# A change to a kernel

A Trainium2 kernel in raw Bass. Each change is traced through the code before it is run; then its result is given, and at the end why.

## The inputs

From the reference program:

~~~python
kernel_name = 'mk_metaformer_d1_conv_nchw256_r2_adef15'
~~~

The reference program's inputs, by name, type and shape:

~~~text
x: float32 [16, 128, 32, 32]
L0_conv_W_qkv: float32 [384, 128]
L0_conv_W_out: float32 [128, 128]
L0_conv_b_out: float32 [128]
L0_conv_g_norm: float32 [128]
L0_conv_g_out: float32 [128]
L0_ffn_gate_w: float32 [128, 8]
L0_ffn_gate_b: float32 [8]
L0_ffn_W1: float32 [8, 128, 256]
L0_ffn_b1: float32 [8, 256]
L0_ffn_W2: float32 [8, 256, 128]
L0_ffn_b2: float32 [8, 128]
~~~

## The kernel

This version passes the check below. Parts that the changes do not touch are left out, as marked.

~~~python
from contextlib import ExitStack
import concourse.bass as bass
from concourse import mybir
ALU = mybir.AluOpType
ACT = mybir.ActivationFunctionType
X_AXIS = mybir.AxisListType.X
F32 = mybir.dt.float32
F32R = mybir.dt.float32r
P = 128
BATCH, CH, TOK = 16, 128, 1024
TILES = TOK // P
HALF = TOK // 2
HT = HALF // P
HEADS, HEAD_DIM = 4, 32
EXPERTS, HIDDEN = 8, 256
# ... lines 16 to 40 stand in the diff
        self.index = pair * 2 + parity
    def plus(self, n):
        return Image(self.pair + (self.parity + n) // 2, (self.parity + n) % 2)
def wait(eng, sem, value):
    if not isinstance(value, int) or value > 0:
        eng.wait_ge(sem, value)
def build(nc, x, w_qkv, w_out, b_out, g_norm, g_out, gate_w, gate_b, w1, b1, w2, b2, out):
# ... lines 48 to 52 left out
    with ExitStack() as ctx:
        def sb(name, shape, dt=F32):
            return ctx.enter_context(nc.sbuf_tensor(name, shape, dt))
        def sem(name):
            return ctx.enter_context(nc.semaphore(name))
        hidden_ps = ctx.enter_context(nc.psum_tensor("hidden_ps", [P, HB, HALF], F32))
        y_ps = ctx.enter_context(nc.psum_tensor("y_ps", [P, 2, HALF], F32))
        ab = ctx.enter_context(nc.psum_tensor("ab", [P, 2, HALF], F32))
# ... lines 61 to 68 left out
        g_out_bc = sb("g_out_bc", [P, P])
        b_out_bc = sb("b_out_bc", [P, P])
        gate_b_bc = sb("gate_b_bc", [P, EXPERTS])
        gate_w_sb = sb("gate_w_sb", [P, EXPERTS])
        w_mean = sb("w_mean", [P, 3])
# ... lines 74 to 76 left out
        wqkv_h = sb("wqkv_h", [P, 3 * P], F32R)
        wqkv_l = sb("wqkv_l", [P, 3 * P], F32R)
        w_out_t = sb("w_out_t", [P, P])
        b1_t = sb("b1_t", [P, EXPERTS * KT])
# ... lines 81 to 86 left out
        xh = sb("xh", [P, TOK], F32R)
        xl = sb("xl", [P, TOK], F32R)
        x_tok = sb("x_tok", [P, 2, TILES, CH])
        bn1 = sb("bn1", [P, TILES, 6])
        st1 = sb("st1", [P, 5, TILES])
        r1 = sb("r1", [P, TILES])
        qkv = sb("qkv", [P, TILES, 3 * P])
        q_stat = sb("q_stat", [P, 3, TILES * HEADS])
        k_part = sb("k_part", [P, P])
        k_max = sb("k_max", [P, 1])
# ... lines 97 to 99 left out
        mix = sb("mix", [P, 2, P])
        q_ch = sb("q_ch", [P, 2, TOK])
        square = sb("square", [P, 2, HALF])
        ss = sb("ss", [P, 2, TILES])
        r_rms = sb("r_rms", [P, TILES])
        x1_tok = sb("x1_tok", [P, TILES, CH])
        bn2 = sb("bn2", [P, TILES, 6])
        st2 = sb("st2", [P, 6, TILES])
        r2 = sb("r2", [P, TILES])
        xf_tok = sb("xf_tok", [P, TILES, CH])
        x1_ch = sb("x1_ch", [P, 2, TOK])
        xf_ch = sb("xf_ch", [P, TOK])
        xfh = sb("xfh", [P, 2, TOK], F32R)
        xfl = sb("xfl", [P, 2, TOK], F32R)
        gate = sb("gate", [P, 6, TILES, EXPERTS])
        gate_stat = sb("gate_stat", [P, 7, TILES])
# ... lines 116 to 122 stand in the diff
        wqkv_c = cw[:, 0, 1, 0:3 * P].rearrange("p (j c) -> p j c", j=3)
        w1_raw = cw[:, 1, 0:4, :].rearrange("p a n -> p (a n)")
        w2_raw = cw[:, 1, 4:8, :].rearrange("p a n -> p (a n)")
        s_load_qkv, s_load_small, s_load_experts = sem("load_qkv"), sem("load_small"), sem("load_experts")
        s_const, s_ident = sem("const_done"), sem("ident_done")
        s_wqkv, s_wtr, s_wready = sem("wqkv_centered"), sem("weights_transposed"), sem("weights_ready")
        s_wsplit = sem("expert_weights_split")
        s_x_in = [sem("x_in0"), sem("x_in1")]
        s_x_split = sem("x_split")
        s_x_tr = sem("x_transposed")
        s_x_tok = sem("x_tok_done")
        s_st1 = sem("stats1_step")
        s_r1 = sem("r1_done")
        s_qkv_mm, s_qkv = sem("qkv_product"), sem("qkv_scaled")
        s_q_max, s_k_part = sem("q_max"), sem("k_part_max")
        s_q_sub, s_k_sub = sem("q_shifted"), sem("k_shifted")
        s_kt_mm, s_k_max, s_kb_mm = sem("k_max_transposed"), sem("k_max_step"), sem("k_max_spread")
        s_exp = sem("exp_done")
        s_q_sum, s_q_norm = sem("q_sum_step"), sem("q_normalised")
        s_c_mm, s_ctx, s_m_mm, s_mix = sem("context"), sem("context_step"), sem("mix_product"), sem("mix_done")
        s_q_tr, s_q_ch = sem("q_transposed"), sem("q_ch_done")
        s_fin, s_square, s_ss = sem("attention_out"), sem("square_done"), sem("square_sum")
        s_rms, s_y, s_x1 = sem("rms_step"), sem("normed_out"), sem("x1_done")
        s_st2, s_r2, s_xf = sem("stats2_step"), sem("r2_done"), sem("xf_done")
        s_o_tr, s_x1_ch = sem("x1_transposed"), sem("x1_ch_done")
        s_g_tr, s_xf_ch = sem("xf_transposed"), sem("xf_ch_done")
        s_xf_split = sem("xf_split")
# ... lines 150 to 156 stand in the diff
        WREADY = 7
        POOL_CONSTS = 4 + EXPERTS
        CREDIT, STORE_CREDIT = 4, 16
        READ_OUT = {"F0": (s_y, 2, 1), "F1": (s_y, 2, 2), "X0": (s_x_tok, 2, 1), "X1": (s_x_tok, 2, 2),
                    "O0": (s_x1_ch, 2, 1), "O1": (s_x1_ch, 2, 2), "G0": (s_xf_ch, 2, 1), "G1": (s_xf_ch, 2, 2),
                    "L": (s_gate, GATE, 1), "KT": (s_k_max, 2, 1), "KB": (s_k_sub, 1, 1), "W": (s_cw_rows, 1, 1),
# ... lines 163 to 178 stand in the diff
            with eng.Fori(0, BATCH // 2 - 1) as pair:
                for parity in range(2):
                    b = Image(pair, parity)
# ... lines 182 to 186 left out
        def _(sp):
# ... lines 188 to 316 left out
        def _(act):
            act.dma_start(w_out_raw[:, :], w_out).then_inc(s_load_small, 16)
            act.dma_start(b1_raw[:, :], b1.rearrange("e (k p) -> (e k) p", p=P)).then_inc(s_load_small, 16)
            act.dma_start(b2_raw[:, :], b2).then_inc(s_load_small, 16)
            act.dma_start(g_out_bc[:, :], g_out.partition_broadcast(P)).then_inc(s_load_small, 16)
# ... lines 322 to 397 stand in the diff
            for i in range(HEADS):
                rows = slice(i * HEAD_DIM, (i + 1) * HEAD_DIM)
                for j in range(HEADS):
                    dve.memset(head_mask[rows, j * HEAD_DIM:(j + 1) * HEAD_DIM],
                               float(HEAD_DIM) ** -0.5 if i == j else 0.0)
            dve.memset(cw_tok[:, 1, :, :], 0.0)
            dve.memset(w_mean[:, 0:1], 0.0).then_inc(s_weighted, CREDIT)
            dve.wait_ge(s_weighted, CREDIT)
            dve.wait_ge(s_const, POOL_CONSTS)
            dve.wait_ge(s_ident, 2)
            dve.wait_ge(s_load_qkv, 32)
            dve.tensor_tensor(wqkv_c, wqkv_raw, g_norm_bc[:, :].unsqueeze(1).broadcast_to((P, 3, P)),
                              ALU.mult).then_inc(s_wqkv, 1)
            dve.wait_ge(s_wqkv, 1)
            dve.tensor_reduce(w_mean[:, :], wqkv_c, X_AXIS, ALU.add).then_inc(s_wqkv, 1)
            dve.wait_ge(s_wqkv, 2)
            dve.tensor_scalar(w_mean[:, :], w_mean[:, :], 1.0 / CH, None, ALU.mult).then_inc(s_wqkv, 1)
# ... lines 415 to 429 left out
            def split_experts():
# ... lines 431 to 434 left out
                dve.wait_ge(s_wsplit, 2)
                dve.tensor_tensor(w1l[:, :, :].rearrange("p e n -> p (e n)"), w1_raw, w1f.bitcast(F32),
                                  ALU.subtract).then_inc(s_wsplit, 1)
# ... lines 438 to 445 stand in the diff
                h, e = u // EXPERTS, u % EXPERTS
                if e % 4 == 0:
                    dve.wait_ge(s_cw_in[h][e // 4], b.index * 16 + 16)
                dve.wait_ge(s_added, b.index * UNITS + u + 1 - WB + CREDIT)
                dve.wait_ge(s_down, b.index * UNITS + u + 1)
# ... lines 451 to 513 stand in the diff
                    dve.wait_ge(s_st2, base + k)
                mean_e, m2_e, mean_o, m2_o = (bn2[:, :, k] for k in (1, 2, 4, 5))
                then(dve.tensor_tensor(st2[:, 0, :], mean_e, mean_o, ALU.subtract), 2)
                then(dve.tensor_tensor(st2[:, 4, :], mean_e, mean_o, ALU.add), 3)
                then(dve.tensor_tensor(st2[:, 1, :], m2_e, m2_o, ALU.add), 4)
                dve.tensor_scalar(st2[:, 5, :], st2[:, 4, :], 0.5, None, ALU.mult)
                dve.tensor_scalar(st2[:, 1, :], st2[:, 1, :], 1.0 / CH, LN_T_EPS, ALU.mult, ALU.add).then_inc(s_st2, 1)
                then(dve.scalar_tensor_tensor(out=st2[:, 2, :], in0=st2[:, 0, :], scalar=0.25, in1=st2[:, 0, :],
                                              op0=ALU.mult, op1=ALU.mult), 6)
                dve.tensor_tensor(st2[:, 3, :], st2[:, 1, :], st2[:, 2, :], ALU.add).then_inc(s_st2, 1)
            def stats1(base):
                def then(ins, k):
                    ins.then_inc(s_st1, 1)
                    dve.wait_ge(s_st1, base + k)
                mean_e, m2_e, mean_o, m2_o = (bn1[:, :, k] for k in (1, 2, 4, 5))
                dve.tensor_tensor(st1[:, 0, :], mean_e, mean_o, ALU.subtract)
                then(dve.tensor_tensor(st1[:, 1, :], m2_e, m2_o, ALU.add), 2)
                dve.tensor_scalar(st1[:, 3, :], st1[:, 1, :], 1.0 / CH, RMS_EPS * LN_C_EPS / CH, ALU.mult, ALU.add)
                then(dve.scalar_tensor_tensor(out=st1[:, 2, :], in0=st1[:, 0, :], scalar=0.25, in1=st1[:, 0, :],
# ... lines 533 to 575 stand in the diff
                    dve.wait_ge(s_x_tok, n * 2 + h + 1)
                    if h == 0:
# ... lines 578 to 603 stand in the diff
                if s == DVE_SLOT["k_max"]:
                    dve.wait_ge(s_kt_mm, n + 1)
                    dve.tensor_reduce(k_max[:, :], ab[:, BANK_OF["KT"], 0:P], X_AXIS, ALU.max).then_inc(s_k_max, 1)
                    dve.wait_ge(s_k_max, n * 2 + 1)
                    dve.tensor_scalar(k_diag[:, :], ident[:, :], k_max[:, 0:1], None, ALU.mult).then_inc(s_k_max, 1)
# ... lines 609 to 611 left out
                    dve.tensor_tensor(k, k, ab[:, BANK_OF["KB"], 0:P].unsqueeze(1).broadcast_to((P, TILES, P)),
                                      ALU.subtract).then_inc(s_k_sub, 1)
                if s == DVE_SLOT["q_sum"]:
# ... lines 615 to 619 left out
                    dve.reciprocal(q_stat[:, 2, :], q_stat[:, 1, :]).then_inc(s_q_sum, 1)
                if s == DVE_SLOT["ctx"]:
                    dve.wait_ge(s_c_mm, n + 1)
                    wait(dve, s_m_mm, n)
                    wait(dve, s_mix, n)
                    dve.tensor_tensor(ctx_t[:, :], ab[:, BANK_OF["C"], 0:P], head_mask[:, :], ALU.mult).then_inc(s_ctx, 1)
# ... lines 626 to 631 stand in the diff
                                             op1=ALU.add).then_inc(s_mix, 1)
            run(dve, body)
        @block.tensor
        def _(pe):
            def parts(out_ap, lhs, rhs, start, stop):
                (lh, ll), (rh, rl) = lhs, rhs
                pe.matmul(out_ap, lh, rh, start=start, stop=False)
                pe.matmul(out_ap, ll, rh, start=False, stop=False)
                return pe.matmul(out_ap, lh, rl, start=False, stop=stop)
            def up(b, s):
# ... lines 642 to 647 stand in the diff
                      (xfh[:, b.parity, cols], xfl[:, b.parity, cols]), True, True).then_inc(s_up, 1)
            def down(b, s):
                u, e, k = s // KT, s // KT % EXPERTS, s % KT
                if k == 0:
# ... lines 652 to 658 stand in the diff
            pe.wait_ge(s_ident, 2)
            pe.wait_ge(s_const, POOL_CONSTS)
            for j in range(3):
                last = pe.transpose(ab[:, 0, j * P:(j + 1) * P], wqkv_raw[:, j, :], ident[:, :])
            last.then_inc(s_wtr, 1)
            pe.wait_ge(s_load_small, 16 * 7)
            n = EXPERTS * KT
            pe.transpose(ab[:, 1, 0:P], w_out_raw[:, :], ident[:, :])
            pe.transpose(ab[:, 1, P:P + n], b1_raw[:, :], ident[0:n, 0:n])
            pe.transpose(ab[:, 1, P + n:P + n + EXPERTS], b2_raw[:, :],
# ... lines 669 to 691 stand in the diff
                                                 mix[:, a2.parity, :], start=True, stop=True)
                            last.then_inc(s_fin, 1)
                        for h in [h for h in range(2) if s == PE_SLOT[f"O{h}"]]:
                            if h == 0:
# ... lines 696 to 714 stand in the diff
                        for h in [h for h in range(2) if s == PE_SLOT[f"X{h}"]]:
                            if h == 0:
                                pe.wait_ge(s_x_in[a1.parity], a1.pair * 16 + 16)
                            turn(f"X{h}", lambda k: x_sb[:, a1.parity, (h * HT + k) * P:(h * HT + k + 1) * P],
                                 s_x_tr)
# ... lines 720 to 729 stand in the diff
                        if s == PE_SLOT["KB"]:
                            pe.wait_ge(s_k_max, n * 2 + 2)
                            pe.matmul(claim("KB")[:, 0:P], ones[:, :], k_diag[:, :], start=True,
                                      stop=True).then_inc(s_kb_mm, 1)
                        if s == PE_SLOT["C"]:
                            pe.wait_ge(s_exp, n * 2 + 2)
                            bank = claim("C")
# ... lines 737 to 739 left out
                            for t in range(TILES):
                                last = pe.matmul(bank[:, P:P + 2], qkv[:, t, P:2 * P], ones[:, 0:2],
                                                 start=t == 0, stop=t == TILES - 1)
                            last.then_inc(s_c_mm, 1)
                        if s == PE_SLOT["M"]:
                            pe.wait_ge(s_ctx, n * 2 + 1)
                            pe.matmul(claim("M")[:, 0:P], ctx_t[:, :], w_out_t[:, :], start=True,
                                      stop=True).then_inc(s_m_mm, 1)
                        for h in [h for h in range(2) if s == PE_SLOT[f"T{h}"]]:
# ... lines 749 to 760 stand in the diff
                        up(a2, s)
            run(pe, body)
# ... lines 763 to 783 left out
~~~

## The check

Each version is built for the chip and then run in the instruction-level simulator with its race detector on. The run must end, and the outputs must be finite and agree with the reference within bounds. A version can fail by a data race, a semaphore race, a deadlock, NaN or inf, wrong values, a read of memory that it has not written, or a refusal by the build. The simulator fills memory that was never written with NaN and refuses most reads of bytes that still belong to an earlier tile.

## Change 1, to the kernel above

~~~diff
--- before.py
+++ after.py
@@ -16,25 +16,28 @@
 KT = HIDDEN // P
 SLOTS = 2 * EXPERTS * KT
 UNITS = 2 * EXPERTS
-AHEAD = 3
+AHEAD = 4
+LOW_AHEAD = 3
 WB = 4
 HB = 4
+GB = 8
+PICKS = 2
 LN_C_EPS, LN_T_EPS, RMS_EPS = 1e-6, 1e-5, 1e-12
 PE_SLOT = {"F0": 0, "F1": 1, "X0": 7, "X1": 8, "O0": 9, "O1": 10, "G0": 12, "G1": 13, "Q0": 14, "Q1": 14,
            "Q2": 15, "Q3": 15, "Q4": 16, "Q5": 16, "Q6": 17, "Q7": 17, "L": 18, "KT": 20, "KB": 22, "W": 25,
-           "C": 26, "T0": 27, "M": 28, "T1": 28}
+           "C": 26, "M": 27, "T0": 28, "T1": 28}
 ACT_SLOT = {"square0": 1, "square1": 2, "x_tok0": 8, "x_tok1": 9, "x1_ch0": 10, "x1_ch1": 11, "xf_ch0": 13,
             "xf_ch1": 14, "exp": 23, "cw_rows": 26, "q_ch0": 28, "q_ch1": 29}
-DVE_SLOT = {"ss0": 2, "ss1": 3, "norm0": 5, "norm1": 6, "bn2_0": 8, "bn2_1": 9, "bn1_0": 10, "xf": 11, "bn1_1": 12,
+BANK_OF = {"F0": 0, "F1": 1, "X0": 0, "X1": 1, "O0": 0, "O1": 1, "G0": 0, "G1": 1, "Q0": 0, "Q1": 1, "Q2": 0, "Q3": 1, "Q4": 0, "Q5": 1, "Q6": 0, "Q7": 1, "L": 0, "KT": 1, "KB": 0, "W": 1, "C": 0, "M": 1, "T0": 0, "T1": 1}
+DVE_SLOT = {"ss0": 2, "ss1": 3, "norm0": 5, "norm1": 6, "bn2_0": 8, "bn2_1": 9, "stats2": 9, "bn1_0": 10, "xf0": 11, "xf1": 11, "bn1_1": 12, "stats1": 12,
             "qkv0": 14, "qkv1": 14, "qkv2": 15, "qkv3": 15, "qkv4": 16, "qkv5": 16, "qkv6": 17, "qkv7": 17,
-            "scores": 18, "q_max": 19, "k_part": 20, "k_max": 21, "k_shift": 22, "pick0": 24, "q_sum": 25,
-            "pick1": 24, "pick2": 24, "ctx": 27, "mix": 29}
+            "scores": 18, "q_max": 19, "k_part": 20, "k_max": 21, "k_shift": 22, "pick": 24, "q_sum": 25,
+            "ctx": 27, "mix": 29}
 POOL_SLOT = {"rms": 3, "x_high": 5, "x_low": 6, "x1": 7, "r2": 10, "r1": 12, "xf_high": 14, "xf_low": 15,
              "q_shift": 20, "q_norm": 25}
+STAGE_1 = ("X0", "X1", "Q0", "Q1", "Q2", "Q3", "Q4", "Q5", "Q6", "Q7", "KT", "KB", "C", "M", "T0", "T1")
 STAGE_2 = ("F0", "F1", "O0", "O1", "G0", "G1", "L", "W")
-BANK_USES = [(name, n % 2, 2 if name in STAGE_2 else 1) for n, name in enumerate(
-    sorted(PE_SLOT, key=lambda name: (PE_SLOT[name], name not in STAGE_2, list(PE_SLOT).index(name))))]
-BANK_OF = {name: bank for name, bank, _ in BANK_USES}
+BANK_ORDER = sorted(STAGE_2 + STAGE_1, key=lambda name: PE_SLOT[name])
 class Image:
     def __init__(self, pair, parity):
         self.pair, self.parity = pair, parity
@@ -116,7 +119,8 @@
         cw_tok = sb("cw_tok", [P, 2, EXPERTS, TILES])
         cw_rows = sb("cw_rows", [EXPERTS * TILES, P])
         cw = sb("cw", [P, 2, EXPERTS, HALF])
-        gh = sb("gh", [P, HB, HALF], F32R)
+        gelu = sb("gelu", [P, HB, HALF])
+        gh = sb("gh", [P, GB, HALF], F32R)
         gl = sb("gl", [P, HB, HALF], F32R)
         weighted = sb("weighted", [P, WB, HALF])
         wqkv_raw = cw[:, 0, 0, 0:3 * P].rearrange("p (j c) -> p j c", j=3)
@@ -150,7 +154,7 @@
         s_lg_mm, s_gate, s_gate_exp = sem("logits"), sem("gate_step"), sem("gate_exp")
         s_cw_mm, s_cw_rows, s_scratch = sem("cw_transposed"), sem("cw_rows_done"), sem("cw_in_dram")
         s_cw_in = [[sem(f"cw_in{h}{q}") for q in range(2)] for h in range(2)]
-        s_up, s_gelu, s_hi, s_lo = sem("up_done"), sem("gelu_done"), sem("high_done"), sem("low_done")
+        s_up, s_gelu, s_lo = sem("up_done"), sem("gelu_done"), sem("low_done")
         s_down, s_weighted, s_added = sem("down_done"), sem("weighted_done"), sem("added_done")
         s_out = [[sem(f"stored{p}{h}") for h in range(2)] for p in range(2)]
         ST1, ST2, GATE = 5, 7, 19
@@ -163,16 +167,21 @@
                     "C": (s_ctx, 2, 2), "T0": (s_q_ch, 2, 1), "M": (s_mix, 1, 1), "T1": (s_q_ch, 2, 2)}
         READ_OUT.update({f"Q{t}": (s_qkv, TILES, t + 1) for t in range(TILES)})
         def last_read_of(name, a1, a2):
-            order = [n for n, bank, _ in BANK_USES if bank == BANK_OF[name]]
-            stage = {n: st for n, _, st in BANK_USES}
-            image = {1: a1, 2: a2}
+            def stage(n):
+                return 2 if n in STAGE_2 else 1
+            order = [n for n in BANK_ORDER if BANK_OF[n] == BANK_OF[name]]
+            image = {1: None if a1 is None else a1.index, 2: None if a2 is None else a2.index}
+            before = {1: (BATCH if a1 is None else a1.index) - 1, 2: -1 if a2 is None else a2.index - 1}
             for n in reversed(order[:order.index(name)]):
-                if image[stage[n]] is not None:
+                if image[stage(n)] is not None:
                     s, per, k = READ_OUT[n]
-                    return s, image[stage[n]].index * per + k
-            s, per, k = READ_OUT[order[-1]]
-            before = (a1.index if a1 is not None else BATCH) - 1
-            return s, before * per + k
+                    return s, image[stage(n)] * per + k
+            for n in reversed(order):
+                index = before[stage(n)]
+                if not isinstance(index, int) or index >= 0:
+                    s, per, k = READ_OUT[n]
+                    return s, index * per + k
+            return None, 0
         def run(eng, body):
             body(None, Image(0, 0), None)
             body(None, Image(0, 1), Image(0, 0))
@@ -322,76 +331,76 @@
             act.dma_start(b_out_bc[:, :], b_out.partition_broadcast(P)).then_inc(s_load_small, 16)
             act.dma_start(gate_b_bc[:, :], gate_b.partition_broadcast(P)).then_inc(s_load_small, 16)
             act.dma_start(gate_w_sb[:, :], gate_w).then_inc(s_load_small, 16)
-            def gelu(b, s):
+            def gelu_high(b, s):
                 act.wait_ge(s_up, b.index * SLOTS + s + 1)
-                bank = hidden_ps[:, s % HB, :]
-                act.activation(bank, bank, ACT.Gelu, bias=b1_t[:, s % UNITS:s % UNITS + 1]).then_inc(s_gelu, 1)
-            def high(b, s):
-                act.wait_ge(s_gelu, b.index * SLOTS + s + 1)
-                act.activation(gh[:, s % HB, :], hidden_ps[:, s % HB, :], ACT.Copy).then_inc(s_hi, 1)
+                act.activation(gh[:, s % GB, :], hidden_ps[:, s % HB, :], ACT.Gelu, bias=b1_t[:, s % UNITS:s % UNITS + 1])
+            def gelu_full(b, s):
+                wait(act, s_lo, b.index * SLOTS + s + 1 - HB)
+                act.activation(gelu[:, s % HB, :], hidden_ps[:, s % HB, :], ACT.Gelu,
+                               bias=b1_t[:, s % UNITS:s % UNITS + 1]).then_inc(s_gelu, 1)
             def body(b, a1, a2):
-                for s in range(SLOTS):
-                    if a2 is not None:
-                        n = a2.index
-                        for h in [h for h in range(2) if s == ACT_SLOT[f"square{h}"]]:
-                            act.wait_ge(s_fin, n * 2 + h + 1)
-                            act.activation(square[:, h, :], ab[:, BANK_OF[f"F{h}"], :], ACT.Square).then_inc(s_square, 1)
-                        for h in [h for h in range(2) if s == ACT_SLOT[f"x1_ch{h}"]]:
-                            if h == 0:
-                                for k in range(2):
-                                    act.wait_ge(s_out[a2.parity][k], a2.pair * 16 + STORE_CREDIT)
-                            act.wait_ge(s_o_tr, n * 2 + h + 1)
-                            act.activation(x1_ch[:, a2.parity, h * HALF:(h + 1) * HALF],
-                                           ab[:, BANK_OF[f"O{h}"], :], ACT.Copy).then_inc(s_x1_ch, 1)
-                        for h in [h for h in range(2) if s == ACT_SLOT[f"xf_ch{h}"]]:
-                            act.wait_ge(s_g_tr, n * 2 + h + 1)
-                            if h == 0:
-                                wait(act, s_xf_split, n * 2)
-                                wait(act, s_lg_mm, n)
-                            act.activation(xf_ch[:, h * HALF:(h + 1) * HALF], ab[:, BANK_OF[f"G{h}"], :], ACT.Copy).then_inc(s_xf_ch, 1)
-                        if s == ACT_SLOT["exp"]:
-                            act.wait_ge(s_gate, n * GATE + 3)
-                            act.activation(gate[:, 1, :, :], gate[:, 0, :, :], ACT.Exp).then_inc(s_gate_exp, 1)
-                        if s == ACT_SLOT["cw_rows"]:
-                            wait(act, s_scratch, n * 16)
-                            act.wait_ge(s_cw_mm, n + 1)
-                            act.activation(cw_rows[:, :], ab[0:EXPERTS * TILES, BANK_OF["W"], 0:P],
-                                           ACT.Copy).then_inc(s_cw_rows, 1)
-                    if a1 is not None:
-                        n = a1.index
-                        for h in [h for h in range(2) if s == ACT_SLOT[f"x_tok{h}"]]:
-                            if h == 0:
-                                wait(act, s_x1, n - 1)
-                            act.wait_ge(s_x_tr, n * 2 + h + 1)
-                            act.activation(x_tok[:, a1.parity, h * HT:(h + 1) * HT, :].rearrange("p t c -> p (t c)"),
-                                           ab[:, BANK_OF[f"X{h}"], :], ACT.Copy).then_inc(s_x_tok, 1)
-                        if s == ACT_SLOT["exp"]:
-                            for sem_sub, j in ((s_q_sub, 0), (s_k_sub, 1)):
-                                act.wait_ge(sem_sub, n + 1)
-                                part = qkv[:, :, j * P:(j + 1) * P]
-                                act.activation(part, part, ACT.Exp).then_inc(s_exp, 1)
-                        for h in [h for h in range(2) if s == ACT_SLOT[f"q_ch{h}"]]:
-                            act.wait_ge(s_q_tr, n * 2 + h + 1)
-                            if h == 0:
-                                wait(act, s_fin, (n - 1) * 2)
-                            act.activation(q_ch[:, a1.parity, h * HALF:(h + 1) * HALF], ab[:, BANK_OF[f"T{h}"], :],
-                                           ACT.Copy).then_inc(s_q_ch, 1)
-                    if b is not None:
-                        if s + AHEAD < SLOTS:
-                            gelu(b, s + AHEAD)
-                        elif a2 is not None:
-                            gelu(a2, s + AHEAD - SLOTS)
-                        if s + AHEAD - 1 < SLOTS:
-                            high(b, s + AHEAD - 1)
-                        elif a2 is not None:
-                            high(a2, s + AHEAD - 1 - SLOTS)
+                for slot in range(SLOTS):
+                    def of_slot(part):
+                        if b is not None:
+                            if slot + AHEAD < SLOTS:
+                                part(b, slot + AHEAD)
+                            elif a2 is not None:
+                                part(a2, slot + AHEAD - SLOTS)
+                    steps(slot, a1, a2)
+                    of_slot(gelu_high)
+                    steps(slot + 0.5, a1, a2)
+                    of_slot(gelu_full)
                 if b is None and a2 is not None:
                     act.wait_ge(s_wready, WREADY)
-                    gelu(a2, 0)
-                    gelu(a2, 1)
-                    high(a2, 0)
-                    gelu(a2, 2)
-                    high(a2, 1)
+                    for s in range(AHEAD):
+                        gelu_high(a2, s)
+                        gelu_full(a2, s)
+            def steps(s, a1, a2):
+                if a2 is not None:
+                    n = a2.index
+                    for h in [h for h in range(2) if s == ACT_SLOT[f"square{h}"]]:
+                        act.wait_ge(s_fin, n * 2 + h + 1)
+                        act.activation(square[:, h, :], ab[:, BANK_OF[f"F{h}"], :], ACT.Square).then_inc(s_square, 1)
+                    for h in [h for h in range(2) if s == ACT_SLOT[f"x1_ch{h}"]]:
+                        if h == 0:
+                            for k in range(2):
+                                act.wait_ge(s_out[a2.parity][k], a2.pair * 16 + STORE_CREDIT)
+                        act.wait_ge(s_o_tr, n * 2 + h + 1)
+                        act.activation(x1_ch[:, a2.parity, h * HALF:(h + 1) * HALF],
+                                       ab[:, BANK_OF[f"O{h}"], :], ACT.Copy).then_inc(s_x1_ch, 1)
+                    for h in [h for h in range(2) if s == ACT_SLOT[f"xf_ch{h}"]]:
+                        act.wait_ge(s_g_tr, n * 2 + h + 1)
+                        if h == 0:
+                            wait(act, s_xf_split, n * 2)
+                            wait(act, s_lg_mm, n)
+                        act.activation(xf_ch[:, h * HALF:(h + 1) * HALF], ab[:, BANK_OF[f"G{h}"], :], ACT.Copy).then_inc(s_xf_ch, 1)
+                    if s == ACT_SLOT["exp"]:
+                        act.wait_ge(s_gate, n * GATE + 3)
+                        act.activation(gate[:, 1, :, :], gate[:, 0, :, :], ACT.Exp).then_inc(s_gate_exp, 1)
+                    if s == ACT_SLOT["cw_rows"]:
+                        wait(act, s_scratch, n * 16)
+                        act.wait_ge(s_cw_mm, n + 1)
+                        act.activation(cw_rows[:, :], ab[0:EXPERTS * TILES, BANK_OF["W"], 0:P],
+                                       ACT.Copy).then_inc(s_cw_rows, 1)
+                if a1 is not None:
+                    n = a1.index
+                    for h in [h for h in range(2) if s == ACT_SLOT[f"x_tok{h}"]]:
+                        if h == 0:
+                            wait(act, s_x1, n - 1)
+                        act.wait_ge(s_x_tr, n * 2 + h + 1)
+                        act.activation(x_tok[:, a1.parity, h * HT:(h + 1) * HT, :].rearrange("p t c -> p (t c)"),
+                                       ab[:, BANK_OF[f"X{h}"], :], ACT.Copy).then_inc(s_x_tok, 1)
+                    if s == ACT_SLOT["exp"]:
+                        for sem_sub, j in ((s_q_sub, 0), (s_k_sub, 1)):
+                            act.wait_ge(sem_sub, n + 1)
+                            part = qkv[:, :, j * P:(j + 1) * P]
+                            act.activation(part, part, ACT.Exp).then_inc(s_exp, 1)
+                    for h in [h for h in range(2) if s == ACT_SLOT[f"q_ch{h}"]]:
+                        act.wait_ge(s_q_tr, n * 2 + h + 1)
+                        if h == 0:
+                            wait(act, s_fin, (n - 1) * 2)
+                        act.activation(q_ch[:, a1.parity, h * HALF:(h + 1) * HALF], ab[:, BANK_OF[f"T{h}"], :],
+                                       ACT.Copy).then_inc(s_q_ch, 1)
             run(act, body)
         @block.vector
         def _(dve):
@@ -438,8 +447,8 @@
                 dve.tensor_tensor(w2l[:, :, :].rearrange("p e n -> p (e n)"), w2_raw, w2f.bitcast(F32),
                                   ALU.subtract).then_inc(s_wsplit, 1)
             def low(b, s):
-                dve.wait_ge(s_hi, b.index * SLOTS + s + 1)
-                dve.tensor_tensor(gl[:, s % HB, :], hidden_ps[:, s % HB, :], gh[:, s % HB, :].bitcast(F32),
+                dve.wait_ge(s_gelu, b.index * SLOTS + s + 1)
+                dve.tensor_tensor(gl[:, s % HB, :], gelu[:, s % HB, :], gh[:, s % GB, :].bitcast(F32),
                                   ALU.subtract).then_inc(s_lo, 1)
             def weigh(b, s):
                 u = s // KT
@@ -451,63 +460,68 @@
                 dve.scalar_tensor_tensor(out=weighted[:, u % WB, :], in0=y_ps[:, u % 2, :], scalar=b2_t[:, e:e + 1],
                                          in1=cw[:, h, e, :], op0=ALU.add, op1=ALU.mult).then_inc(s_weighted, 1)
             def body(b, a1, a2):
-                for s in range(SLOTS):
-                    if a2 is not None:
-                        n = a2.index
-                        for h in [h for h in range(2) if s == DVE_SLOT[f"ss{h}"]]:
-                            if h == 0:
-                                wait(dve, s_rms, n * 2)
-                            dve.wait_ge(s_square, n * 2 + h + 1)
-                            dve.tensor_reduce(ss[:, 0, h * HT:(h + 1) * HT],
-                                              square[:, h, :].rearrange("p (t c) -> p t c", c=CH),
-                                              X_AXIS, ALU.add).then_inc(s_ss, 1)
-                        for h in [h for h in range(2) if s == DVE_SLOT[f"norm{h}"]]:
-                            dve.wait_ge(s_rms, n * 2 + 2)
-                            if h == 0:
-                                wait(dve, s_o_tr, n * 2)
-                                wait(dve, s_xf, n)
-                            for t in range(h * HT, (h + 1) * HT):
-                                k = t - h * HT
-                                last = dve.scalar_tensor_tensor(
-                                    out=x1_tok[:, t, :], in0=ab[:, BANK_OF[f"F{h}"], k * P:(k + 1) * P], scalar=r_rms[:, t:t + 1],
-                                    in1=g_out_bc[:, :], op0=ALU.mult, op1=ALU.mult)
-                            last.then_inc(s_y, 1)
-                        for h in [h for h in range(2) if s == DVE_SLOT[f"bn2_{h}"]]:
-                            dve.wait_ge(s_x1, n + 1)
-                            if h == 0:
-                                wait(dve, s_r2, n)
-                            for t in range(h * HT, (h + 1) * HT):
-                                last = dve.bn_stats(bn2[:, t, :], x1_tok[:, t, :])
-                        if s == DVE_SLOT["bn2_1"]:
-                            base = n * ST2
-                            last.then_inc(s_st2, 1)
-                            dve.wait_ge(s_st2, base + 1)
-                            stats2(base)
-                        if s == DVE_SLOT["xf"]:
-                            dve.wait_ge(s_r2, n + 1)
-                            wait(dve, s_g_tr, n * 2)
-                            for t in range(TILES):
-                                last = dve.tensor_scalar(xf_tok[:, t, :], x1_tok[:, t, :], st2[:, 5, t:t + 1],
-                                                         r2[:, t:t + 1], ALU.subtract, ALU.mult)
-                            last.then_inc(s_xf, 1)
-                        if s == DVE_SLOT["scores"]:
-                            gate_scores(n)
-                        for k in [k for k in range(3) if s == DVE_SLOT[f"pick{k}"]]:
-                            gate_pick(n, k)
-                    if a1 is not None:
-                        attention(s, a1, a2)
+                for slot in range(SLOTS):
+                    steps(slot, a1, a2)
                     if b is not None:
-                        if s + AHEAD - 1 < SLOTS:
-                            low(b, s + AHEAD - 1)
+                        if slot + LOW_AHEAD < SLOTS:
+                            low(b, slot + LOW_AHEAD)
                         elif a2 is not None:
-                            low(a2, s + AHEAD - 1 - SLOTS)
-                        if s % KT == KT - 1:
-                            weigh(b, s)
+                            low(a2, slot + LOW_AHEAD - SLOTS)
+                    steps(slot + 0.5, a1, a2)
+                    if b is not None and slot % KT == KT - 1:
+                        weigh(b, slot)
                 if b is None and a2 is None:
                     split_experts()
                 if b is None and a2 is not None:
-                    low(a2, 0)
-                    low(a2, 1)
+                    for s in range(LOW_AHEAD):
+                        low(a2, s)
+            def steps(s, a1, a2):
+                if a2 is not None:
+                    n = a2.index
+                    for h in [h for h in range(2) if s == DVE_SLOT[f"ss{h}"]]:
+                        if h == 0:
+                            wait(dve, s_rms, n * 2)
+                        dve.wait_ge(s_square, n * 2 + h + 1)
+                        dve.tensor_reduce(ss[:, 0, h * HT:(h + 1) * HT],
+                                          square[:, h, :].rearrange("p (t c) -> p t c", c=CH),
+                                          X_AXIS, ALU.add).then_inc(s_ss, 1)
+                    for h in [h for h in range(2) if s == DVE_SLOT[f"norm{h}"]]:
+                        dve.wait_ge(s_rms, n * 2 + 2)
+                        if h == 0:
+                            wait(dve, s_o_tr, n * 2)
+                            wait(dve, s_xf, n * 2)
+                        for t in range(h * HT, (h + 1) * HT):
+                            k = t - h * HT
+                            last = dve.scalar_tensor_tensor(
+                                out=x1_tok[:, t, :], in0=ab[:, BANK_OF[f"F{h}"], k * P:(k + 1) * P], scalar=r_rms[:, t:t + 1],
+                                in1=g_out_bc[:, :], op0=ALU.mult, op1=ALU.mult)
+                        last.then_inc(s_y, 1)
+                    for h in [h for h in range(2) if s == DVE_SLOT[f"bn2_{h}"]]:
+                        dve.wait_ge(s_x1, n + 1)
+                        if h == 0:
+                            wait(dve, s_r2, n)
+                        for t in range(h * HT, (h + 1) * HT):
+                            last = dve.bn_stats(bn2[:, t, :], x1_tok[:, t, :])
+                        if h == 1:
+                            last.then_inc(s_st2, 1)
+                    if s == DVE_SLOT["stats2"]:
+                        dve.wait_ge(s_st2, n * ST2 + 1)
+                        stats2(n * ST2)
+                    for h in [h for h in range(2) if s == DVE_SLOT[f"xf{h}"]]:
+                        if h == 0:
+                            dve.wait_ge(s_r2, n + 1)
+                            wait(dve, s_g_tr, n * 2)
+                        for t in range(h * HT, (h + 1) * HT):
+                            last = dve.tensor_scalar(xf_tok[:, t, :], x1_tok[:, t, :], st2[:, 5, t:t + 1],
+                                                     r2[:, t:t + 1], ALU.subtract, ALU.mult)
+                        last.then_inc(s_xf, 1)
+                    if s == DVE_SLOT["scores"]:
+                        gate_scores(n)
+                    first = 4 + int((s - DVE_SLOT["pick"]) * 2) * PICKS
+                    for k in range(max(first, 4), min(first + PICKS, GATE + 1)):
+                        gate_pick(n, k)
+                if a1 is not None:
+                    attention(s, a1, a2)
             def stats2(base):
                 def then(ins, k):
                     ins.then_inc(s_st2, 1)
@@ -533,43 +547,60 @@
                                               op0=ALU.mult, op1=ALU.mult), 3)
                 then(dve.tensor_tensor(st1[:, 2, :], st1[:, 2, :], st1[:, 3, :], ALU.add), 4)
                 dve.tensor_scalar(st1[:, 4, :], st1[:, 2, :], 1.0 + RMS_EPS / CH, None, ALU.mult).then_inc(s_st1, 1)
-            def gate_step(n, k, ins):
-                ins.then_inc(s_gate, 1)
-                dve.wait_ge(s_gate, n * GATE + k)
             def over_experts(k):
                 return gate_stat[:, k, :].unsqueeze(2).broadcast_to((P, TILES, EXPERTS))
             def gate_scores(n):
                 logits = ab[:, BANK_OF["L"], 0:TILES * EXPERTS].rearrange("p (t e) -> p t e", e=EXPERTS)
                 dve.wait_ge(s_lg_mm, n + 1)
-                gate_step(n, 1, dve.tensor_tensor(gate[:, 2, :, :], logits, gate_b_bc[:, :].unsqueeze(1).broadcast_to(
-                    (P, TILES, EXPERTS)), ALU.add))
-                gate_step(n, 2, dve.tensor_reduce(gate_stat[:, 0, :], gate[:, 2, :, :], X_AXIS, ALU.max))
+                dve.tensor_tensor(gate[:, 2, :, :], logits, gate_b_bc[:, :].unsqueeze(1).broadcast_to(
+                    (P, TILES, EXPERTS)), ALU.add).then_inc(s_gate, 1)
+                dve.wait_ge(s_gate, n * GATE + 1)
+                dve.tensor_reduce(gate_stat[:, 0, :], gate[:, 2, :, :], X_AXIS, ALU.max).then_inc(s_gate, 1)
+                dve.wait_ge(s_gate, n * GATE + 2)
                 dve.tensor_tensor(gate[:, 0, :, :], gate[:, 2, :, :], over_experts(0), ALU.subtract).then_inc(s_gate, 1)
-            def gate_pick(n, part):
+            def gate_pick(n, k):
                 ranks = rank[:, :].unsqueeze(1).broadcast_to((P, TILES, EXPERTS))
-                g = lambda k: gate[:, k, :, :]
-                if part == 0:
+                exps, probs, first, rest, second = (gate[:, i, :, :] for i in range(1, 6))
+                def maximum(j, src):
+                    return dve.tensor_reduce(gate_stat[:, j, :], src, X_AXIS, ALU.max)
+                if k == 4:
                     dve.wait_ge(s_gate_exp, n + 1)
-                    gate_step(n, 4, dve.tensor_reduce(gate_stat[:, 1, :], g(1), X_AXIS, ALU.add))
-                    gate_step(n, 5, dve.reciprocal(gate_stat[:, 2, :], gate_stat[:, 1, :]))
-                    gate_step(n, 6, dve.tensor_tensor(g(2), g(1), over_experts(2), ALU.mult))
-                if part == 1:
-                    gate_step(n, 7, dve.tensor_reduce(gate_stat[:, 3, :], g(2), X_AXIS, ALU.max))
-                    gate_step(n, 8, dve.tensor_tensor(g(3), g(2), over_experts(3), ALU.is_equal))
-                    gate_step(n, 9, dve.tensor_tensor(g(3), g(3), ranks, ALU.mult))
-                    gate_step(n, 10, dve.tensor_reduce(gate_stat[:, 4, :], g(3), X_AXIS, ALU.max))
-                    gate_step(n, 11, dve.tensor_tensor(g(3), g(3), over_experts(4), ALU.is_equal))
-                if part == 2:
-                    gate_step(n, 12, dve.scalar_tensor_tensor(out=g(4), in0=g(3), scalar=-2.0, in1=g(2),
-                                                              op0=ALU.mult, op1=ALU.add))
-                    gate_step(n, 13, dve.tensor_reduce(gate_stat[:, 5, :], g(4), X_AXIS, ALU.max))
-                    gate_step(n, 14, dve.tensor_tensor(g(5), g(4), over_experts(5), ALU.is_equal))
-                    gate_step(n, 15, dve.tensor_tensor(g(5), g(5), ranks, ALU.mult))
-                    gate_step(n, 16, dve.tensor_reduce(gate_stat[:, 6, :], g(5), X_AXIS, ALU.max))
-                    gate_step(n, 17, dve.tensor_tensor(g(5), g(5), over_experts(6), ALU.is_equal))
-                    gate_step(n, 18, dve.tensor_tensor(g(3), g(3), g(5), ALU.add))
+                    step = dve.tensor_reduce(gate_stat[:, 1, :], exps, X_AXIS, ALU.add)
+                else:
+                    dve.wait_ge(s_gate, n * GATE + k - 1)
+                if k == 5:
+                    step = dve.reciprocal(gate_stat[:, 2, :], gate_stat[:, 1, :])
+                if k == 6:
+                    step = dve.tensor_tensor(probs, exps, over_experts(2), ALU.mult)
+                if k == 7:
+                    step = maximum(3, probs)
+                if k == 8:
+                    step = dve.tensor_tensor(first, probs, over_experts(3), ALU.is_equal)
+                if k == 9:
+                    step = dve.tensor_tensor(first, first, ranks, ALU.mult)
+                if k == 10:
+                    step = maximum(4, first)
+                if k == 11:
+                    step = dve.tensor_tensor(first, first, over_experts(4), ALU.is_equal)
+                if k == 12:
+                    step = dve.scalar_tensor_tensor(out=rest, in0=first, scalar=-2.0, in1=probs, op0=ALU.mult,
+                                                    op1=ALU.add)
+                if k == 13:
+                    step = maximum(5, rest)
+                if k == 14:
+                    step = dve.tensor_tensor(second, rest, over_experts(5), ALU.is_equal)
+                if k == 15:
+                    step = dve.tensor_tensor(second, second, ranks, ALU.mult)
+                if k == 16:
+                    step = maximum(6, second)
+                if k == 17:
+                    step = dve.tensor_tensor(second, second, over_experts(6), ALU.is_equal)
+                if k == 18:
+                    step = dve.tensor_tensor(first, first, second, ALU.add)
+                if k == 19:
                     wait(dve, s_cw_mm, n)
-                    dve.tensor_tensor(cw_tok[:, 0, :, :].rearrange("p e t -> p t e"), g(3), g(2), ALU.mult).then_inc(s_gate, 1)
+                    step = dve.tensor_tensor(cw_tok[:, 0, :, :].rearrange("p e t -> p t e"), first, probs, ALU.mult)
+                step.then_inc(s_gate, 1)
             def attention(s, a1, a2):
                 n = a1.index
                 for h in [h for h in range(2) if s == DVE_SLOT[f"bn1_{h}"]]:
@@ -578,26 +609,26 @@
                         wait(dve, s_r1, n)
                     for t in range(h * HT, (h + 1) * HT):
                         last = dve.bn_stats(bn1[:, t, :], x_tok[:, a1.parity, t, :])
-                if s == DVE_SLOT["bn1_1"]:
-                    last.then_inc(s_st1, 1)
+                    if h == 1:
+                        last.then_inc(s_st1, 1)
+                if s == DVE_SLOT["stats1"]:
                     dve.wait_ge(s_st1, n * ST1 + 1)
                     stats1(n * ST1)
-                if True:
-                    for t in [t for t in range(TILES) if s == DVE_SLOT[f"qkv{t}"]]:
-                        if t == 0:
-                            dve.wait_ge(s_r1, n + 1)
-                            wait(dve, s_c_mm, n)
-                            wait(dve, s_q_tr, n * 2)
-                        dve.wait_ge(s_qkv_mm, n * TILES + t + 1)
-                        bank = BANK_OF[f"Q{t}"]
-                        dve.tensor_scalar(qkv[:, t, :], ab[:, bank, 0:3 * P], r1[:, t:t + 1], None,
-                                          ALU.mult).then_inc(s_qkv, 1)
+                for t in [t for t in range(TILES) if s == DVE_SLOT[f"qkv{t}"]]:
+                    if t == 0:
+                        dve.wait_ge(s_r1, n + 1)
+                        wait(dve, s_c_mm, n)
+                        wait(dve, s_q_tr, n * 2)
+                    dve.wait_ge(s_qkv_mm, n * TILES + t + 1)
+                    dve.tensor_scalar(qkv[:, t, :], ab[:, BANK_OF[f"Q{t}"], 0:3 * P], r1[:, t:t + 1], None,
+                                      ALU.mult).then_inc(s_qkv, 1)
                 if s == DVE_SLOT["q_max"]:
                     dve.wait_ge(s_qkv, n * TILES + TILES)
                     dve.tensor_reduce(q_stat[:, 0, :].rearrange("p (t h) -> p t h", h=HEADS),
                                       qkv[:, :, 0:P].rearrange("p t (h d) -> p t h d", d=HEAD_DIM),
                                       X_AXIS, ALU.max).then_inc(s_q_max, 1)
                 if s == DVE_SLOT["k_part"]:
+                    dve.wait_ge(s_qkv, n * TILES + TILES)
                     wait(dve, s_kt_mm, n)
                     dve.tensor_reduce(k_part[:, :], qkv[:, :, P:2 * P].rearrange("p t c -> p c t"),
                                       X_AXIS, ALU.max).then_inc(s_k_part, 1)
@@ -626,6 +657,7 @@
                     dve.reciprocal(k_recip[:, :], ab[:, BANK_OF["C"], P:P + 1]).then_inc(s_ctx, 1)
                 if s == DVE_SLOT["mix"]:
                     dve.wait_ge(s_m_mm, n + 1)
+                    dve.wait_ge(s_ctx, n * 2 + 2)
                     wait(dve, s_fin, (n - 1) * 2)
                     dve.scalar_tensor_tensor(out=mix[:, a1.parity, :], in0=ab[:, BANK_OF["M"], 0:P],
                                              scalar=k_recip[:, 0:1], in1=b_out_bc[:, :], op0=ALU.mult,
@@ -642,6 +674,7 @@
                 e, k, h = s // KT % EXPERTS, s % KT, s // UNITS
                 if s == 0:
                     pe.wait_ge(s_xf_split, b.index * 2 + 2)
+                wait(pe, s_gelu, b.index * SLOTS + s + 1 - HB)
                 cols = slice(h * HALF, (h + 1) * HALF)
                 rows = slice(k * P, (k + 1) * P)
                 parts(hidden_ps[:, s % HB, :], (w1h[:, e, rows], w1l[:, e, rows]),
@@ -652,7 +685,7 @@
                     pe.wait_ge(s_weighted, b.index * UNITS + u - 1 + CREDIT)
                 pe.wait_ge(s_lo, b.index * SLOTS + s + 1)
                 last = parts(y_ps[:, u % 2, :], (w2h[:, e * KT + k, :], w2l[:, e * KT + k, :]),
-                             (gh[:, s % HB, :], gl[:, s % HB, :]), k == 0, k == KT - 1)
+                             (gh[:, s % GB, :], gl[:, s % HB, :]), k == 0, k == KT - 1)
                 if k == KT - 1:
                     last.then_inc(s_down, 1)
             pe.wait_ge(s_wqkv, 6)
@@ -669,23 +702,24 @@
                          ident[0:EXPERTS, 0:EXPERTS]).then_inc(s_wtr, 1)
             pe.wait_ge(s_wready, WREADY)
             def body(b, a1, a2):
-                def claim(name):
+                def claim(name, known=()):
                     s, count = last_read_of(name, a1, a2)
-                    wait(pe, s, count)
+                    if s is not None and s not in known:
+                        wait(pe, s, count)
                     return ab[:, BANK_OF[name], :]
                 def turn(name, src, done):
                     bank = claim(name)
                     for k in range(HT):
                         last = pe.transpose(bank[:, k * P:(k + 1) * P], src(k), ident[:, :])
                     last.then_inc(done, 1)
-                for s in range(SLOTS):
+                def steps(s):
                     if a2 is not None:
                         n = a2.index
                         for h in [h for h in range(2) if s == PE_SLOT[f"F{h}"]]:
                             if h == 0:
                                 pe.wait_ge(s_mix, n + 1)
                                 pe.wait_ge(s_q_ch, n * 2 + 2)
-                            bank = claim(f"F{h}")
+                            bank = claim(f"F{h}", known=(s_mix, s_q_ch) if h == 0 else ())
                             for k in range(HT):
                                 t = h * HT + k
                                 last = pe.matmul(bank[:, k * P:(k + 1) * P], q_ch[:, a2.parity, t * P:(t + 1) * P],
@@ -696,19 +730,18 @@
                                 pe.wait_ge(s_x1, n + 1)
                             turn(f"O{h}", lambda k: x1_tok[:, h * HT + k, :], s_o_tr)
                         for h in [h for h in range(2) if s == PE_SLOT[f"G{h}"]]:
-                            if h == 0:
-                                pe.wait_ge(s_xf, n + 1)
+                            pe.wait_ge(s_xf, n * 2 + h + 1)
                             turn(f"G{h}", lambda k: xf_tok[:, h * HT + k, :], s_g_tr)
                         if s == PE_SLOT["L"]:
                             pe.wait_ge(s_xf_ch, n * 2 + 2)
-                            bank = claim("L")
+                            bank = claim("L", known=(s_xf_ch,))
                             for t in range(TILES):
                                 last = pe.matmul(bank[:, t * EXPERTS:(t + 1) * EXPERTS], xf_ch[:, t * P:(t + 1) * P],
                                                  gate_w_sb[:, :], start=True, stop=True)
                             last.then_inc(s_lg_mm, 1)
                         if s == PE_SLOT["W"]:
                             pe.wait_ge(s_gate, n * GATE + GATE)
-                            pe.transpose(claim("W")[:, 0:P],
+                            pe.transpose(claim("W", known=(s_gate,))[:, 0:P],
                                          cw_tok[:, :, :, :].rearrange("p a e t -> p (a e t)"), ident[:, :]).then_inc(s_cw_mm, 1)
                     if a1 is not None:
                         n = a1.index
@@ -720,10 +753,9 @@
                         for t in [t for t in range(TILES) if s == PE_SLOT[f"Q{t}"]]:
                             if t == 0:
                                 pe.wait_ge(s_x_split, n * 2 + 2)
-                            if True:
-                                cols = slice(t * P, (t + 1) * P)
-                                parts(claim(f"Q{t}")[:, 0:3 * P], (xh[:, cols], xl[:, cols]),
-                                      (wqkv_h[:, :], wqkv_l[:, :]), True, True).then_inc(s_qkv_mm, 1)
+                            cols = slice(t * P, (t + 1) * P)
+                            parts(claim(f"Q{t}")[:, 0:3 * P], (xh[:, cols], xl[:, cols]),
+                                  (wqkv_h[:, :], wqkv_l[:, :]), True, True).then_inc(s_qkv_mm, 1)
                         if s == PE_SLOT["KT"]:
                             pe.wait_ge(s_k_part, n + 1)
                             pe.transpose(claim("KT")[:, 0:P], k_part[:, :], ident[:, :]).then_inc(s_kt_mm, 1)
@@ -749,12 +781,16 @@
                             if h == 0:
                                 pe.wait_ge(s_q_norm, n + 1)
                             turn(f"T{h}", lambda k: qkv[:, h * HT + k, 0:P], s_q_tr)
+                for slot in range(SLOTS):
+                    steps(slot)
                     if b is not None:
-                        if s + AHEAD < SLOTS:
-                            up(b, s + AHEAD)
+                        if slot + AHEAD < SLOTS:
+                            up(b, slot + AHEAD)
                         elif a2 is not None:
-                            up(a2, s + AHEAD - SLOTS)
-                        down(b, s)
+                            up(a2, slot + AHEAD - SLOTS)
+                    steps(slot + 0.5)
+                    if b is not None:
+                        down(b, slot)
                 if b is None and a2 is not None:
                     pe.wait_ge(s_wsplit, 4)
                     for s in range(AHEAD):
~~~

### Trace

1. The hunks in order.
 - Constants: AHEAD 3 to 4, new LOW_AHEAD 3, GB 8, PICKS 2. PE order becomes C 26, M 27, T0 28, T1 28. `"pick0"/"pick1"/"pick2"` become `"pick": 24`. `stats1`, `stats2`, `xf0`, `xf1` are named, and the bank table is explicit.
 - Buffers: new `gelu` [P,4,512] F32, and `gh` grows to 8 slots.
 - Semaphores: `s_hi` is removed.
 - `last_read_of`: rewritten, with a None case.
 - ACT: `high` is removed. `gelu_high` writes `gh` and `gelu_full` writes `gelu`; the second increments `s_gelu`.
 - DVE: `low` reads `gelu`, steps run at half slots, `xf` is split with two `s_xf` increments, picks run one k at a time, and `mix` waits on `s_ctx`.
 - PE: `up` waits on `s_gelu`, `down` reads `gh[s % GB]`, `claim` takes `known`, and G waits on `s_xf` n*2+h+1.

2. Operands. ACT reads PSUM `hidden_ps` and writes SBUF `gh` (F32R) and `gelu` (F32); both are legal. DVE `low` reads two SBUF tensors and writes SBUF. All start at partition 0.

3. Space. `gelu` adds 8 KiB and `gh` adds 8 KiB, so 16 KiB per partition. Several allocations are left out, so the total cannot be formed. The large visible ones (cw 32, expert weights about 32, hidden buffers 40, image buffers) leave no visible overflow of about 208 KiB.

4. `hidden_ps` reuse. `up(s)` overwrites bank s%4 and waits `s_gelu` >= s+1-4. For s=4 that is 1, which `gelu_full(0)` supplies after `gelu_high(0)`. The Trainium skill (PSUM page) calls the ScalarE queue strict FIFO, and the increment is on the later of the two reads. Closed by `wait(pe, s_gelu, b.index * SLOTS + s + 1 - HB)`.

5. `gelu` reuse. `gelu_full(4)` writes slot 0 after `wait(act, s_lo, ... + 1 - HB)` = 1, so `low(0)` has read it.

6. `gh` reuse. `gelu_high(8)` needs `s_up` 9. PE issues `up(8)` at slot 4, after `down(3)`, and matmuls complete in program order. `down(0)` is therefore finished, and it had itself waited for `low(0)`. Eight slots suffice.

7. `gl` reuse has only four slots. Is `low(4)`, which writes `gl[0]`, ordered after `down(0)`, which reads `gl[0]`? PE at slot 0 issues `up(4)` and then `down(0)`. `low(4)` waits only for `s_gelu` 5, which follows `up(4)`, not `down(0)`. DVE runs `low(4)` at slot 1, before `weigh(b, 1)`, whose wait on `s_down` would have covered slots 0 and 1. Slot 1 has no DVE step. For odd s the preceding `weigh(b, s-4)` does cover `down(s-4)`; for even s no earlier `weigh` does, and for s = 4 nothing shown does. This is an unordered write after read. In ordinary timing `down(0)` follows directly on `up(4)`, while two long activations precede `low(4)`, so actual overlap is unlikely.

8. Bank order. Even-bank order: F0, X0, O0, G0, Q0, Q2, Q4, Q6, L, KB, C, T0. Odd-bank: F1, X1, O1, G1, Q1, Q3, Q5, Q7, KT, W, M, T1. T0 waits on C's last read (`s_ctx` 2), T1 on M's (`s_mix` 1). `known` skips for F0: its predecessor is T0 (`s_q_ch` 1), and the wait is already n*2+2. L follows Q6 through `s_qkv`, or G0 when a1 is None; then the wait on `s_xf_ch` n*2+2 covers it. W follows KT via `s_k_max`, not in known, so that wait stays; when a1 is None it falls on G1 and is also waited for.

9. Does T1 at PE slot 28 stall against `mix` at DVE slot 29? DVE must pass `weigh(27)`, given by `down(27)` already issued, and `low(31)`, whose `up(31)` was issued at PE slot 27. `mix` stands before `low` in slot 29, and M was issued at 27. It proceeds.

10. `xf` counts. Two increments per image; `norm0` waits n*2, and G waits n*2+1 and n*2+2. The values agree.

11. Gate picks. `first = 4 + int((s - 24) * 2) * 2`. At s=23.5, first is 2 and range(4,4) is empty. At 24: k 4,5. At 24.5: 6,7. At 25: 8,9. At 25.5: 10,11. At 26: 12,13. At 26.5: 14,15. At 27: 16,17. At 27.5: 18,19. All sixteen run, each waiting for k-1. The last two run only in half-slot 27.5.

12. Who needs k=19? PE `"W": 25` runs `pe.wait_ge(s_gate, n * GATE + GATE)`, value n*19+19, inside `steps(25)`. That stands before `up(29)` and before `down(b, 25)`. Can DVE reach 27.5 meanwhile?

13. Take the first body with b, a2 present: b index 0, a2 index 1. PE stops at slot 25 for `s_gate` 38. DVE passes slot 24: picks 4,5, `low(27)`, picks 6,7. At slot 25: picks 8,9, q_sum, `low(28)` (its `up(28)` was issued at PE slot 24), picks 10,11. `s_gate` stands at 19+11 = 30.

14. Next on DVE, slot 25 is odd: `weigh(b, 25)`, u=12, waits `s_down` >= 0*16+13. `down(b, 25)` is what brings `s_down` to 13, and it sits behind PE's W wait. Before it, `down(23)` gave 12. PE waits for pick 19, which is behind `weigh(25)` on DVE, and `weigh(25)` waits for PE. The cycle is closed. The old picks were all at DVE slot 24, before `weigh(25)`, so the old W at 25 was served.

15. Could an escape exist? `s_gate` is incremented only by DVE in the lines shown, and `s_down` only by `down`. In `body(None, 1, 0)` b is None, `weigh` is not run, and the picks finish, so the prologue passes. Every body holding both b and a2 blocks.

16. Weighing. The `gl` ordering gap (step 7) lies earlier in the same body but depends on how the detector judges order. The wait cycle between PE slot 25 and DVE slot 25 holds on every schedule and cannot be passed. The forecast is a hang, with a data race on `gl` as the second possibility.

Verdict before the run: it deadlocks (chance of passing: 3 in 100).

### Result

The version deadlocked.

~~~text
DeadlockException: Deadlock detected!
simulate(): machine quiescent with 9 timeline(s) still parked — deadlock:
  Core 0: PE waits for DVE, DVE waits for PE.
  The program has branches, so an instruction said to be still to come may never run.
  Core 0: PE is stuck at I-3225 (EventSemaphore, just before kernel.py:744): gate_step (Sem149) is 17 and must be >= 19. DVE I-1775 (TensorTensor, kernel.py:599) would add 1, but comes 3 instructions after I-1771, where DVE is stuck; 58 more instructions would add to it.
  Core 0: DVE is stuck at I-1771 (EventSemaphore, just before kernel.py:656): context (Sem128) is 1 and must be >= 2. PE I-3244 (Matmult, kernel.py:773) would add 1, but comes 18 instructions after I-3225, where PE is stuck; 2 more instructions would add to it.
  Core 0: ACT is stuck at I-706 (Activation, kernel.py:383): cw_transposed (Sem151) is 0 and must be >= 1. PE I-3226 (Matmult, kernel.py:744) would add 1, but comes 1 instruction after I-3225, where PE is stuck; 3 more instructions would add to it.
  Core 0: PL is stuck at I-269 (TensorTensor, kernel.py:273): square_sum (Sem136) is 2 and must be >= 4. DVE I-1822 (TensorReduce, kernel.py:485) would add 1, but comes 22 instructions after I-1771, where DVE is stuck; 5 more instructions would add to it.
  Core 0: SP is stuck at I-59 (DMACopy, kernel.
~~~

## Trying a fix

PE waits in `W` (slot 25) for `s_gate` 19 of image 0; it is 17. DVE waits for `context`, which is `s_c_mm`, at 2. This is `body(None, 1, 0)`: with `PICKS = 2`, picks 16 and 17 run at slot 27, then `ctx` for image 1 waits for PE's `C` at slot 26, behind `W`. Picks 18 and 19 stand at 27.5, so step 15 is wrong that this body passes. Steps 12 to 14 hold for later bodies, where `weigh(b, 25)` closes a cycle earlier. All sixteen picks must therefore end by 25.5. Four per half slot do that and keep the spreading. Step 7's gap also needs closing: at odd slots `low` overwrites `gl` that an even `down` may still read. A completion count for even `down` costs no SBUF, unlike more `gl` slots.

~~~diff
--- before.py
+++ after.py
@@ -22,5 +22,5 @@
 HB = 4
 GB = 8
-PICKS = 2
+PICKS = 4
 LN_C_EPS, LN_T_EPS, RMS_EPS = 1e-6, 1e-5, 1e-12
 PE_SLOT = {"F0": 0, "F1": 1, "X0": 7, "X1": 8, "O0": 9, "O1": 10, "G0": 12, "G1": 13, "Q0": 14, "Q1": 14,
@@ -157,4 +157,5 @@
         s_up, s_gelu, s_lo = sem("up_done"), sem("gelu_done"), sem("low_done")
         s_down, s_weighted, s_added = sem("down_done"), sem("weighted_done"), sem("added_done")
+        s_down_first = sem("down_first_done")
         s_out = [[sem(f"stored{p}{h}") for h in range(2)] for p in range(2)]
         ST1, ST2, GATE = 5, 7, 19
@@ -448,4 +449,6 @@
                                   ALU.subtract).then_inc(s_wsplit, 1)
             def low(b, s):
+                if s % KT == 0:
+                    wait(dve, s_down_first, b.index * UNITS + s // KT + 1 - HB // KT)
                 dve.wait_ge(s_gelu, b.index * SLOTS + s + 1)
                 dve.tensor_tensor(gl[:, s % HB, :], gelu[:, s % HB, :], gh[:, s % GB, :].bitcast(F32),
@@ -687,4 +690,6 @@
                 last = parts(y_ps[:, u % 2, :], (w2h[:, e * KT + k, :], w2l[:, e * KT + k, :]),
                              (gh[:, s % GB, :], gl[:, s % HB, :]), k == 0, k == KT - 1)
+                if k == 0:
+                    last.then_inc(s_down_first, 1)
                 if k == KT - 1:
                     last.then_inc(s_down, 1)
~~~

Picks 4 to 19 now run at 24, 24.5, 25 and 25.5, before both `weigh(b, 25)` and `ctx`, so `W` is served. `low(4)` waits for one even `down`, which is `down(0)`; `low(a2, 0)` at slot 29 waits for `down(b, 28)`, behind `T1`, whose `mix` stands earlier in DVE slot 29. No SBUF is added and the new semaphore replaces the removed `s_hi`. The main risk is a second fault in later bodies or left-out Pool lines that the early deadlock hid. Chance of passing: 82 in 100.

The patched version passed the check.

The run confirms that four picks per half slot and the even-`down` count, taken together, pass; neither hunk was run alone, so the `gl` wait is not proven needed, and nothing was run on a chip. The patch cures the cycle and gives up part of the spreading: four half slots hold the picks, not eight. "All sixteen picks must therefore end by 25.5" holds only while `W` stays at 25; moving `W` and `cw_rows` later is another place to try.

## Why change 1 failed

The deciding rule comes from the code and the message: an engine passes its waits in program order, and here each missing increment lies behind the other engine's wait. A chip would hang too: the Trainium skill's page on debugging hangs lists unsatisfiable semaphore waits as a cause. Before the change all picks stood at DVE slot 24, ahead of both `weigh(b, 25)` and `ctx`.

For `gl` the rule is that a write needs an order after the last read of the same slot. Before the change `low` ran two slots ahead, so `weigh` had always waited for the `down` that read the slot. `LOW_AHEAD = 3` takes that cover from the even `down`.

The trace in hindsight. The forecast of a deadlock was right, but by a partly wrong cause. Steps 11 and 12 decided it: k=19 comes only at 27.5, while PE wants it at slot 25.

Step 15 is false: "the picks finish, so the prologue passes". With b None, DVE still runs `ctx` at slot 27. Step 16 is false in naming "PE slot 25 and DVE slot 25" as the cycle met; it was PE slot 25 against DVE slot 27. The `weigh` cycle of steps 13 and 14 follows from the code, but the run stopped before it.

Step 7's `gl` gap was not reached either. The patched version closes it with `s_down_first`. Step 3's space doubt is settled, since the version built.

To carry over. When a chain of dependent steps is spread over later slots, compare its last step with every consumer's slot, and walk the prologue bodies too, listing each wait that the producing engine meets before that last step.
